# A change to a kernel

A Trainium2 kernel in raw Bass. Each change is traced through the code before it is run; then its result is given, and at the end why.

## The inputs

From the reference program:

~~~python
kernel_name = 'mk_gnn_preln_d4_gnn_r32_31c411'
~~~

The reference program's inputs, by name, type and shape:

~~~text
x: float32 [256, 512]
src: int32 [8192]
dst: int32 [8192]
edge_attr_20: float32 [8192, 20]
edge_attr_3: float32 [8192, 3]
edge_attr_64: float32 [8192, 64]
edge_type_8: int32 [8192]
edge_weight: float32 [8192]
L0_gnn_W: float32 [512, 512]
L0_gnn_b: float32 [512]
L1_gnn_W: float32 [512, 512]
L1_gnn_a_src: float32 [8, 64]
L1_gnn_a_dst: float32 [8, 64]
L1_gnn_et_emb: float32 [8, 8]
L1_gnn_ln_gamma: float32 [512]
L1_gnn_ln_beta: float32 [512]
L2_gnn_W_in2f_s: float32 [128, 128]
L2_gnn_W_in2f_v: float32 [128, 128]
L2_gnn_Wf1: float32 [20, 128]
L2_gnn_bf1: float32 [128]
L2_gnn_Wf2: float32 [128, 768]
L2_gnn_bf2: float32 [768]
L2_gnn_W1_s: float32 [256, 128]
L2_gnn_W1_v: float32 [256, 128]
L2_gnn_W2_s: float32 [128, 128]
L2_gnn_W2_v: float32 [128, 128]
L3_gnn_W1: float32 [1088, 512]
L3_gnn_b1: float32 [512]
L3_gnn_W2: float32 [512, 512]
L3_gnn_b2: float32 [512]
L3_gnn_W3: float32 [1024, 512]
L3_gnn_b3: float32 [512]
L3_gnn_W4: float32 [512, 512]
L3_gnn_b4: float32 [512]
L3_gnn_gamma: float32 [512]
L3_gnn_beta: float32 [512]
~~~

## The kernel

This version passes the check below. Parts that the changes do not touch are left out, as marked.

~~~python
from contextlib import ExitStack
import numpy as np
import concourse.bass as bass
from concourse import mybir
F32 = mybir.dt.float32
F32R = mybir.dt.float32r
BF16 = mybir.dt.bfloat16
I32 = mybir.dt.int32
U8 = mybir.dt.uint8
ALU = mybir.AluOpType
ACT = mybir.ActivationFunctionType
AX = mybir.AxisListType.X
P = 128
N = 256
NH = N // P
E = 8192
C = 512
KC = C // P
T = E // P
G = 4
GE = G * P
NG = T // G
HD = 8
F = 128
RBF = 20
LN_EPS = 1e-5
LOG2 = float(np.log(2.0))
Y0 = float(1.0 / np.sqrt(4.0 * np.pi))
# ... lines 29 to 34 left out
NQ = 16
# ... lines 36 to 42 left out
def gnn_stack(nc, d, out, layers=4):
    with ExitStack() as ctx:
        sems = {}
        def sem(name):
            if name not in sems:
                sems[name] = ctx.enter_context(nc.semaphore(name))
            return sems[name]
        def sb(name, shape, dt=F32):
            return ctx.enter_context(nc.sbuf_tensor(name, shape, dt))
# ... lines 52 to 54 left out
        PS = ctx.enter_context(nc.psum_tensor("PS", [P, 8 * BANK], F32))
        def bank(k, n=1):
            return PS[:, k * BANK:(k + n) * BANK]
        node_row = sb("node_row", [P, N])
        node_col = sb("node_col", [P, NH])
        ident = sb("ident", [P, P])
# ... lines 61 to 68 left out
        X = sb("X", [P, NH, C])
        Hn = sb("Hn", [P, NH, C])
        WN = sb("WN", [P, KC, C])
        LW_32 = under("LW_32", 8 * C, F32)
        HID = sb("HID", [P, 4, 2, GE], F32R)
        LW = LW_32[:].rearrange("p (k c) -> p k c", k=8)
        V = sb("V", [P, 4, C])
        U = sb("U", [P, 3584])
# ... lines 77 to 82 stand in the diff
        rs = sb("rs", [P, 4, NH])
        ST_16 = under("ST_16", 2 * NH * GE)
        ST = sb("ST", [P, 2, NH, GE], F32R)
        DT_16 = under("DT_16", 2 * NH * GE)
        DT = sb("DT", [P, 2, NH, GE], F32R)
# ... lines 88 to 90 left out
        TAB = sb("TAB", [P, 2, 2, NH, C], F32R)
# ... lines 92 to 101 left out
        WEA = sb("WEA", [P, 2, C], F32R)
# ... lines 103 to 105 left out
        EB = sb("EB", [P, 2, GE], F32R)
# ... lines 107 to 110 left out
        part = sb("part", [P, 2 * NH * HD])
# ... lines 112 to 123 left out
        W1sv = sb("W1sv", [P, 2, 2, F])
        W2sv = sb("W2sv", [P, 2, F])
# ... lines 126 to 156 left out
        hT = u(2048, KC, N)
        l1_t = u(2056, NH, C)
# ... lines 159 to 176 left out
        UA = [u(0, 2, C), u(1024, 2, C)]
        l3_buf = {"a": [u(m * GE, GE) for m in range(G)], "b": [u(2048 + k * C, C) for k in range(2)]}
        l2_agg = u(0, NH, 8, F)
        aggT = WN[:].rearrange("p a b -> p (a b)").rearrange("p (a b) -> p a b", a=8)
        SV = u(2048, 4, N)
        s2 = u(3072, 2, N)
        agg3 = u(0, NH, C)
        h3T = WF2_32[:].rearrange("p (a b) -> p a b", a=KC)
# ... lines 185 to 206 left out
        def soft_step(t):
# ... lines 208 to 220 stand in the diff
            if isinstance(g, int) and not 0 <= n < T:
# ... lines 222 to 249 left out
        def _(sp):
# ... lines 251 to 286 left out
                sp.wait_ge(sem("f_ev"), t + 1)
# ... lines 288 to 311 left out
            if layers > 2:
                def filter_load(t):
                    if t >= 4:
                        sp.wait_ge(sem("l2_msg"), t - 3)
# ... lines 316 to 327 left out
                for t in range(T):
                    if t >= 4:
                        filter_load(t)
                    if t == T // 2 and layers > 3:
                        sp.wait_ge(sem("f_w_ps"), (KP + 4) * G)
                        load(sp, LW, d["L3_W1ab"], "L3_W1ab")
                    late = loop_tile(t - 5)
# ... lines 335 to 346 stand in the diff
                for r in (64, 96):
# ... lines 348 to 358 left out
                sp.wait_ge(sem("l3_w2split"), 1)
# ... lines 360 to 368 stand in the diff
                      allow_small_or_imprecise_dtypes=True).then_inc(sem("iotas"), 1)
            pool.iota(node_col[:], [[P, NH]], base=0, channel_multiplier=1,
                      allow_small_or_imprecise_dtypes=True).then_inc(sem("iotas"), 1)
            pool.iota(part[:, 2:3].bitcast(I32), [[0, 1]], base=0, channel_multiplier=1).then_inc(sem("iotas"), 1)
# ... lines 373 to 377 left out
            def onehot_T(dst, row_, b, g):
                for h in range(NH):
# ... lines 380 to 385 stand in the diff
                        pool.wait_ge(sem("l1_hs_ps"), g * G - G)
                    onehot_T(ST, src_row, b, g).then_inc(sem("l1_st"), 1)
# ... lines 388 to 399 left out
                        pool.wait_ge(sem("l2_scat"), g * G - G)
# ... lines 401 to 409 left out
            if layers > 3:
                pool.wait_ge(sem("l1_mg_ps"), 1)
                pool.memset(f(EB[:]), 1.0).then_inc(sem("l3_eb"), 1)
        @block.scalar
        def _(act):
            chain = Chain(act, "act_chain")
            act.preload_act_table_set("natural_log_exp_and_others")
            def rsqrt_guess(tag, v, y):
                act.wait_ge(sem("rsqrt_v"), RSQRT.index(tag) + 1)
# ... lines 419 to 425 stand in the diff
                    act.activation(dst[:, 2 * q:2 * q + 2, :].rearrange("p a b -> p (a b)"), bank(k0 + q),
                                   ACT.Copy).then_inc(sem("turned"), 1)
            act.wait_ge(sem("in_idx_runs"), 16)
            act.activation(idx_bytes[:], idx_runs, ACT.Copy).then_inc(sem("idx_bytes"), 1)
            def sources(t0, t1):
                fl = lambda a: a.rearrange("p a b -> p (a b)")
                for t in range(t0, t1, G):
                    for j in range(t, t + G):
                        last = act.activation(fl(SN16[1][:, j:j + 1]), node_row16[:], ACT.Square,
                                              bias=src_neg[:, T // 2 + j:T // 2 + j + 1])
                    chain(last)
                    act.activation(fl(SN16[1][:, t:t + G]), fl(SN16[1][:, t:t + G]), ACT.Relu, bias=1.0,
                                   scale=-1.0).then_inc(sem("l0_sources"), 1)
# ... lines 439 to 476 left out
                act.activation(stage, filter_bank(t), ACT.Copy, scale=ew[:, t:t + 1]).then_inc(sem("f_ev"), 1)
# ... lines 478 to 483 left out
                act.wait_ge(sem("in_l2_weights"), 80)
# ... lines 485 to 534 left out
            if layers > 2:
# ... lines 536 to 540 left out
                    act.wait_ge(sem("turned_ps"), 2 * TURNS.index("n2") + k + 1)
                    act.activation(hT[:, :, k * P:(k + 1) * P], bank(3 + k).rearrange("p (a b) -> p a b", a=4),
                                   ACT.Copy).then_inc(sem("turned"), 1)
# ... lines 544 to 548 left out
                    act.wait_ge(sem("l2_msg"), t + 1)
                    act.wait_ge(sem("l2_outer"), t + 1)
                    if free:
                        act.wait_ge(sem("l2_scat"), t - 1)
                    act.activation(MSG[:, q, 0], l2_m[:, q, 0:8].rearrange("p a b -> p (a b)"),
                                   ACT.Copy).then_inc(sem("l2_hi"), 1)
                def outer(t, q, free):
# ... lines 556 to 558 left out
                    for k in range(3):
                        last = act.activation(l2_m[:, q, 2 + k], l2_m[:, q, 8], ACT.Copy,
                                              scale=Yv[:, bass.ds(t, 1), k])
# ... lines 562 to 573 left out
                for i in range(1, NG // 2 - 1):
                    group(i, 0, False, False)
# ... lines 576 to 587 stand in the diff
                act.preload_act_table_set("mish")
                transposed("n3", 3, h3T)
# ... lines 590 to 596 stand in the diff
                        act.wait_ge(sem("l3a_ps"), n + 1)
# ... lines 598 to 600 left out
                    else:
                        act.wait_ge(sem("l3b_x"), n + 1)
                        hi, x = MSG[:, j // 2, 0, j % 2 * C:(j % 2 + 1) * C], y
                        if n >= G:
                            act.wait_ge(sem("l3_scat"), n + 1 - G)
# ... lines 606 to 609 left out
                def body(g, p, steps=G, a=True):
                    for kind, n, j in l3_units(g, steps, a):
                        activated(kind, n, j, p)
                body(0, 0)
                body(1, 1)
                for i in range(1, NG // 2):
# ... lines 616 to 637 stand in the diff
                        m = pe.matmul(bank(k0 + h), xT[:, k, h * P:(h + 1) * P], w[:, w0 + k, :],
                                      start=start and k == 0, stop=stop and k == nk - 1)
                return m
# ... lines 641 to 662 left out
                    pe.wait_ge(sem("turned"), 2 * TURNS.index("n0") + 2)
# ... lines 664 to 708 left out
                    pe.wait_ge(sem("f_ev"), t)
                elif t >= 2:
                    pe.wait_ge(sem("f_ev"), t - 1)
# ... lines 712 to 721 left out
            if layers > 1:
# ... lines 723 to 725 left out
                    pe.wait_ge(sem("turned"), 2 * TURNS.index("n1") + q + 1)
# ... lines 727 to 731 left out
                pe.wait_ge(sem("in_l2_weights"), 80)
# ... lines 733 to 793 left out
                pe.wait_ge(sem("f_ev"), KP * G)
# ... lines 795 to 803 left out
                m.then_inc(sem("l1_den"), 1)
# ... lines 805 to 834 left out
# ... lines 835 to 842 stand in the diff
                    m.then_inc(sem("turned_ps"), 1)
                pe.wait_ge(sem("in_l2_weights"), 80)
                pe.wait_ge(sem("f_ev"), KT * G)
                for h in range(NH):
                    pe.wait_ge(sem("turned"), 2 * TURNS.index("n2") + h + 1)
# ... lines 848 to 851 left out
                def gather(t):
# ... lines 853 to 855 left out
                    if t >= 3:
                        pe.wait_ge(sem("l2_msg"), t - 2)
# ... lines 858 to 861 left out
                def scatter(t, g, b, j, start, stop):
# ... lines 863 to 865 left out
                    for h in range(NH):
                        for c in range(2):
# ... lines 868 to 873 stand in the diff
# ... lines 874 to 887 left out
                for i in range(1, NG // 2 - 1):
                    group(i, 0, False, False)
# ... lines 890 to 941 stand in the diff
# ... lines 942 to 951 left out
                def scatter(n, b, j):
                    pe.wait_ge(sem("l3b_lo"), n + 1)
                    first, last = isinstance(n, int) and n == 0, isinstance(n, int) and n == T - 1
                    for h in range(NH):
                        s = slice(j % 2 * C, (j % 2 + 1) * C)
# ... lines 957 to 973 stand in the diff
                        tile = l3_tile(g, m - 2)
                        if tile is not None:
                            if tile[1] == 0:
# ... lines 977 to 1014 stand in the diff
            tt, ts, stt, cp = dve.tensor_tensor, dve.tensor_scalar, dve.scalar_tensor_tensor, dve.tensor_copy
            def split(hi, lo, src):
                chain(cp(hi, src))
# ... lines 1018 to 1052 stand in the diff
                return last
# ... lines 1054 to 1060 left out
            chain(ts(part[:, 5:6].bitcast(I32), part[:, 2:3].bitcast(I32), 3, None, ALU.logical_shift_right))
            chain(cp(part[:, 0:2], part[:, 4:6].bitcast(I32)))
            chain(ts(part[:, 8:8 + NQ], node_row[:, 0:NQ], part[:, 1:2], None, ALU.is_equal))
# ... lines 1064 to 1069 stand in the diff
            chain(cp(dst_col[:], idx_raw[:, 1]))
# ... lines 1071 to 1085 left out
                dve.tensor_reduce(r_v, r_sq, AX, ALU.add).then_inc(sem("rsqrt_v"), 1)
# ... lines 1087 to 1089 left out
                dve.wait_ge(sem("rsqrt_y"), RSQRT.index("r2") + 1)
# ... lines 1091 to 1110 left out
            cp(rs[:, 0], bank(2)[:, 0:2 * NH:2]).then_inc(sem("rsqrt_v"), 1)
            dve.wait_ge(sem("rsqrt_y"), RSQRT.index("deg") + 1)
# ... lines 1113 to 1123 left out
            if layers > 1:
# ... lines 1125 to 1132 left out
                chain(stt(type_factor, bank(7).rearrange("p (t h) -> p t h", t=T), 1.0,
                          ew[:].unsqueeze(2).to_broadcast([P, T, HD]), ALU.add, ALU.mult))
# ... lines 1135 to 1142 stand in the diff
                dve.wait_ge(sem("f_split_hi"), 1)
                tt(WF2[:, 1], raw_f[:, 0], f(WF2[:, 0]), ALU.subtract).then_inc(sem("f_split"), 1)
                tt(BF2[32:33], raw_f[32:33, 1], f(BF2[32:33]), ALU.subtract).then_inc(sem("f_split"), 1)
                def filter_low(g):
                    hi, lo = filter_hid(g)
                    dve.wait_ge(sem("f_hi"), g + 1)
                    tt(lo, soft[g % 2], f(hi), ALU.subtract).then_inc(sem("f_lo"), 1)
# ... lines 1150 to 1269 left out
                tt(L[:], L[:], active, ALU.subtract).then_inc(sem("l1_shift"), 1)
                dve.wait_ge(sem("l1_p"), 1)
                split3(lambda k: P24[:, :, k], L[:], active).then_inc(sem("l1_p24"), 1)
                def message(t, b, j, wait):
# ... lines 1274 to 1278 left out
                    tt(l1_m[:, q].rearrange("p (a b) -> p a b", a=HD), bank(4 + q).rearrange("p (a b) -> p a b", a=HD),
                       p, ALU.mult).then_inc(sem("l1_msg"), 1)
# ... lines 1281 to 1286 stand in the diff
                    for j in range(G):
                        t = g * G + j
                        message(t, b, j, not (begin and j < 2))
                        if not (begin and j == 0):
# ... lines 1291 to 1296 stand in the diff
                    group(i, 0, False, False)
                    group(i, 1, False, False)
                group(NG // 2 - 1, 0, False, False)
# ... lines 1300 to 1321 stand in the diff
                    dve.wait_ge(sem("l2_tab"), h + 1)
                    last = stt(TAB[:, 0, 1, h], bank(5 + h), float(1.0 / np.sqrt(F)), f(TAB[:, 0, 0, h]),
# ... lines 1324 to 1341 left out
                    tt(m[:, 1], m[:, 1], w[:, 1], ALU.mult).then_inc(sem("l2_msg"), 1)
# ... lines 1343 to 1358 left out
                    group(i, 1, False, False)
# ... lines 1360 to 1391 stand in the diff
                raw = u(0, 3, C)
                chain(cp(WEA[:, 0], raw[:, 0]))
# ... lines 1394 to 1397 left out
                def features(g, b):
                    dve.wait_ge(sem("in_ea"), g * 32 + 32)
                    cp(EA[:, b], ea_raw).then_inc(sem("l3_ea_hi"), 1)
# ... lines 1401 to 1405 left out
                        dve.wait_ge(sem("l3a_ps"), g * G - G)
                    features(g, b)
                    onehot_T(ST, src_row, b, g)
                def onehots_D(g, b):
                    onehot_T(DT, dst_row, b, g).then_inc(sem("l3_onehots"), 1)
                def onehots_E(g, b, wait):
                    if wait:
                        dve.wait_ge(sem("l3_scat"), g * G - G)
# ... lines 1414 to 1417 left out
                onehots_D(0, 0)
# ... lines 1419 to 1426 stand in the diff
                    else:
                        c = slice(j % 2 * C, (j % 2 + 1) * C)
# ... lines 1429 to 1431 left out
                    tt(lo, l3_scratch(kind, n, j), f(hi), ALU.subtract).then_inc(sem(f"l3{kind}_lo"), 1)
                def biased(n, j):
                    dve.wait_ge(sem("l3b_ps"), n + 1)
                    tt(l3_scratch("b", n, j), l3_bank("b", n, j), B2[:], ALU.add).then_inc(sem("l3b_x"), 1)
                def body(g, p, nxt=True):
                    early = isinstance(g, int) and g < 2
                    for kind, n, j in l3_units(g, G, True):
                        if kind == "b":
                            biased(n, j)
                            continue
                        if n > LAG:
                            low("b", n - 1 - LAG, (j - 1 - LAG) % G, p)
                        low(kind, n, j, p)
                        if nxt and kind == "a" and j == 0:
                            onehots(g + 1, 1 - p, not (isinstance(g, int) and g == 0))
                        if nxt and kind == "a" and j == 1:
                            onehots_D(g + 1, 1 - p)
                        if kind == "a" and j == G - 1:
                            onehots_E(g, p, not early)
# ... lines 1451 to 1458 left out
                for kind, n, j in l3_units(NG, LAG, False):
# ... lines 1460 to 1487 stand in the diff
    "idx_rows": lambda a: np.stack([a["src"], a["dst"]]),
    "types": lambda a: np.repeat(a["edge_type_8"].reshape(T // NQ, NQ, P).transpose(1, 0, 2).reshape(NQ, E // NQ), HD, axis=0),
# ... lines 1490 to 1498 left out
    "emb": lambda a: np.tile(a["L1_gnn_et_emb"], (NQ, 1)),
# ... lines 1500 to 1534 left out
~~~

## The check

Each version is built for the chip and then run in the instruction-level simulator with its race detector on. The run must end, and the outputs must be finite and agree with the reference within bounds. A version can fail by a data race, a semaphore race, a deadlock, NaN or inf, wrong values, a read of memory that it has not written, or a refusal by the build. The simulator fills memory that was never written with NaN and refuses most reads of bytes that still belong to an earlier tile.

## Change 1, to the kernel above

~~~diff
--- before.py
+++ after.py
@@ -77,6 +77,7 @@
         stats = sb("stats", [P, NH, 6])
         mv = sb("mv", [P, NH, 2])
         mlog2 = sb("mlog2", [P, 1])
+        eps = sb("eps", [P, 1])
         a_col = sb("a_col", [P, 2, KC])
         l2_table = nc.dram_tensor("l2_filter_w", (T, P, C), F32, kind="Internal").ap()
         nt = sb("nt", [P, 2, NH, HD])
@@ -208,13 +209,14 @@
             return (KP + (t - 6) // 8, (t - 6) % 8) if t >= 6 and (t - 6) % 8 < 3 else None
         def low_group(t):
             return KP + t // 8 - 1 if t % 8 == 1 and t > 8 else None
+        turned_bank = (4, 7, 0, 1)
         def l2_bank(t):
             return bank((4, 5, 7)[t % 3])
         def hidden_bank(g):
             return bank(7)
-        RSQRT = ("n0", "r2", "deg", "n1", "n1o", "n2", "n3", "n3o")
+        RSQRT = ("n0", "r2", "deg", "n1", "n1o", "n2", "n3", "n3o0", "n3o1")
         NORMS = ("n0", "n1", "n2", "n3")
-        TURNS = ("n0", "n1", "n2", "n3", "n3a", "n3u")
+        TURNS = ("n0", "n1", "n2", "n3")
         LAG = 5
         def l3_tile(g, m):
             n = g * G + m - LAG
@@ -335,12 +337,12 @@
                     if late is not None:
                         filter_store(late)
             if layers > 3:
-                sp.wait_ge(sem("l1_out"), 1)
+                sp.wait_ge(sem("x_done"), 2)
                 load(sp, V[:, 0], row(d["L3_b3"]), "l3_vectors")
                 load(sp, V[:, 1], row(d["L3_b4"]), "l3_vectors")
                 load(sp, V[:, 2], row(d["L3_gamma"]), "l3_vectors")
                 load(sp, V[:, 3], row(d["L3_beta"]), "l3_vectors")
-                sp.wait_ge(sem("l2_out"), 1)
+                sp.wait_ge(sem("l2_ps"), NH)
                 load(sp, WN[:], d["L3_W2"], "L3_W2")
                 for r in range(2):
                     load(sp, u(0, 3, C)[64 * r:64 * r + 64, 0], d["W1c"], "l3_edge_weights")
@@ -360,9 +362,10 @@
                 load(sp, WN[:], d["L3_W4"], "L3_W4")
                 sp.wait_ge(sem("l3_tab_ps"), 2)
                 load(sp, LW, d["L3_W3"], "L3_W3")
-            sp.wait_ge(sem("x_done"), layers)
-            sp.dma_start(out, X[:]).then_inc(sem("out"), 16)
-            sp.wait_ge(sem("out"), 16)
+            for h in range(NH):
+                sp.wait_ge(sem("x_done"), 4 + h)
+                sp.dma_start(out[:, h], X[:, h]).then_inc(sem("out"), 16)
+            sp.wait_ge(sem("out"), 16 * NH)
         @block.gpsimd
         def _(pool):
             pool.iota(node_row[:], [[1, N]], base=0, channel_multiplier=0,
@@ -380,6 +383,11 @@
                     last = pool.tensor_scalar(dst[:, b, h], row_[:, g * GE:(g + 1) * GE], node_col[:, h:h + 1], None,
                                               ALU.is_equal)
                 return last
+            c = 1.0 / float(np.sqrt(2 * F))
+            pool.wait_ge(sem("in_l2_weights"), 80)
+            for w, scale in ((W1sv[:, 0, 0], c * Y0), (W1sv[:, 0, 1], c / float(np.sqrt(3.0))), (W1sv[:, 1, 0], c),
+                             (W1sv[:, 1, 1], c * Y0), (W2sv[:], 1.0 / float(np.sqrt(F)))):
+                pool.tensor_scalar(w, w, scale, None, ALU.mult).then_inc(sem("l2_scaled"), 1)
             if layers > 1:
                 def sources(g, b, wait):
                     if wait:
@@ -419,7 +427,13 @@
                 chain(act.activation(y, v, ACT.Ln))
                 act.activation(y, y, ACT.Exp, scale=-0.5).then_inc(sem("rsqrt_y"), 1)
             def norm(tag):
-                rsqrt_guess(tag, rs[:, 0], rs[:, 1])
+                act.wait_ge(sem("rsqrt_v"), RSQRT.index(tag) + 1)
+                chain(act.activation(rs[:, 1], mv[:, :, 1], ACT.Ln, bias=eps[:, 0:1]))
+                act.activation(rs[:, 1], rs[:, 1], ACT.Exp, scale=-0.5).then_inc(sem("rsqrt_y"), 1)
+            def norm_half(tag, h):
+                act.wait_ge(sem("rsqrt_v"), RSQRT.index(tag) + 1)
+                chain(act.activation(rs[:, 1, h:h + 1], mv[:, h, 1:2], ACT.Ln, bias=eps[:, 0:1]))
+                act.activation(rs[:, 1, h:h + 1], rs[:, 1, h:h + 1], ACT.Exp, scale=-0.5).then_inc(sem("rsqrt_y"), 1)
             def transposed(tag, k0, dst):
                 for q in range(2):
                     act.wait_ge(sem("turned_ps"), 2 * TURNS.index(tag) + q + 1)
@@ -576,12 +590,16 @@
                     group(i, 1, False, False)
                 group(NG // 2 - 1, 0, False, False)
                 group(NG // 2 - 1, 1, False, True)
-                act.wait_ge(sem("l2_aggT_ps"), 1)
+                act.wait_ge(sem("l2_scat"), T)
+                for k in range(2):
+                    act.activation(l2_agg[:, 1, 4 * k:4 * k + 4].rearrange("p a b -> p (a b)"), bank(2 + k),
+                                   ACT.Copy).then_inc(sem("l2_agg_act"), 1)
                 for k in (0, 3):
-                    act.activation(aggT[:, 2 * k:2 * k + 2].rearrange("p a b -> p (a b)"), bank(4 + k),
+                    act.wait_ge(sem("l2_aggT_ps"), k + 1)
+                    act.activation(aggT[:, 2 * k:2 * k + 2].rearrange("p a b -> p (a b)"), bank(turned_bank[k]),
                                    ACT.Copy).then_inc(sem("l2_aggT_act"), 1)
                 act.wait_ge(sem("l2_S_ps"), 1)
-                act.activation(s2[:, 0], bank(4)[:, 0:N], ACT.Softplus).then_inc(sem("l2_S_ln"), 1)
+                act.activation(s2[:, 0], bank(2)[:, 0:N], ACT.Softplus).then_inc(sem("l2_S_ln"), 1)
                 act.preload_act_table_set("natural_log_exp_and_others")
             if layers > 3:
                 norm("n3")
@@ -590,7 +608,7 @@
                 for w in range(2):
                     act.wait_ge(sem("l3_tab_ps"), w + 1)
                     for h in range(NH):
-                        act.activation(TAB[:, w, 0, h], bank((5, 1)[w] + h), ACT.Copy).then_inc(sem("l3_tab_hi"), 1)
+                        act.activation(TAB[:, w, 0, h], bank((1, 5)[w] + h), ACT.Copy).then_inc(sem("l3_tab_hi"), 1)
                 def activated(kind, n, j, p):
                     y = l3_scratch(kind, n, j)
                     if kind == "a":
@@ -616,22 +634,27 @@
                     body(i * 2, 0)
                     body(i * 2 + 1, 1)
                 body(NG, 0, steps=LAG, a=False)
-                transposed("n3a", 0, hT)
+                act.wait_ge(sem("l3_scat"), T)
+                act.activation(agg3[:, 1], bank(7), ACT.Copy).then_inc(sem("l3_agg_act"), 1)
+                act.wait_ge(sem("l3_turned_ps"), 2)
+                act.activation(hT[:, :, P:N], bank(1).rearrange("p (a b) -> p a b", a=KC),
+                               ACT.Copy).then_inc(sem("l3_hT_act"), 1)
                 for h in range(NH):
                     act.wait_ge(sem("l3_u_x"), h + 1)
                     act.activation(UA[0][:, h], UA[0][:, h], ACT.Mish).then_inc(sem("l3_u"), 1)
                 act.preload_act_table_set("natural_log_exp_and_others")
-                norm("n3o")
+                for h in range(NH):
+                    norm_half(f"n3o{h}", h)
         @block.tensor
         def _(pe):
             def transpose_nodes(tag, src, k0):
-                pe.wait_ge(sem("h_ready"), NORMS.index(tag) + 1)
-                for k in range(KC):
-                    for h in range(NH):
+                for h in range(NH):
+                    pe.wait_ge(sem("h_ready"), NORMS.index(tag) * NH + h + 1)
+                    for k in range(KC):
                         o = bank(k0 + k // 2)[:, (k % 2) * N + h * P:(k % 2) * N + h * P + P]
                         m = pe.transpose(o, src[:, h, k * P:(k + 1) * P], ident[:])
-                    if k % 2:
-                        m.then_inc(sem("turned_ps"), 1)
+                        if h and k % 2:
+                            m.then_inc(sem("turned_ps"), 1)
             def node_mm(k0, xT, w, nk=KC, w0=0, start=True, stop=True):
                 for h in range(NH):
                     for k in range(nk):
@@ -835,8 +858,8 @@
                 for t in range(KP * G, KT * G):
                     filter_tile(t)
             if layers > 2:
-                pe.wait_ge(sem("h_ready"), NORMS.index("n2") + 1)
-                for h in range(NH):
+                for h in range(NH):
+                    pe.wait_ge(sem("h_ready"), NORMS.index("n2") * NH + h + 1)
                     for k in range(4):
                         src = Hn[:, h, 0:F] if k == 0 else Hn[:, h, F + k - 1:C:3]
                         m = pe.transpose(bank(3 + h)[:, k * P:(k + 1) * P], src, ident[:])
@@ -868,6 +891,8 @@
                             m = both(bank(2 * h + c), EN[:, b, j, h * P:(h + 1) * P],
                                      MSG[:, j % 2, 0, c * C:(c + 1) * C], MSG[:, j % 2, 1, c * C:(c + 1) * C],
                                      start, stop)
+                        if stop and h == 0:
+                            m.then_inc(sem("l2_scat_h0"), 1)
                     m.then_inc(sem("l2_scat"), 1)
                 def group(i, b, first, last):
                     g = i * 2 + b
@@ -890,52 +915,66 @@
                     group(i, 1, False, False)
                 group(NG // 2 - 1, 0, False, False)
                 group(NG // 2 - 1, 1, False, True)
+                pe.wait_ge(sem("l2_msg"), T - 1)
+                pe.wait_ge(sem("f_ev"), T)
+                for h in range(NH):
+                    for k in range(4):
+                        src = X[:, h, 0:F] if k == 0 else X[:, h, F + k - 1:C:3]
+                        pe.matmul(bank(5 + h)[:, k * F:(k + 1) * F], ident[:], src, start=True, stop=False,
+                                  skip_group_check=True)
                 scatter(T - 1, NG - 1, 1, G - 1, False, True)
                 for h in range(NH):
-                    pe.wait_ge(sem("l2_agg"), h + 1)
                     for k in range(8):
-                        m = pe.transpose(bank(4 + k // 2)[:, (k % 2) * N + h * P:(k % 2) * N + h * P + P],
+                        if k % 4 == 0:
+                            pe.wait_ge(sem("l2_agg_act" if h else "l2_agg"), k // 4 + 1)
+                        m = pe.transpose(bank(turned_bank[k // 2])[:, (k % 2) * N + h * P:(k % 2) * N + h * P + P],
                                          l2_agg[:, h, k], ident[:])
-                m.then_inc(sem("l2_aggT_ps"), 1)
+                        if h and k % 2:
+                            m.then_inc(sem("l2_aggT_ps"), 1)
+                pe.wait_ge(sem("l2_scaled"), 5)
                 pe.wait_ge(sem("l2_aggT_act"), 1)
-                pe.wait_ge(sem("in_l2_weights"), 80)
                 for k in range(2):
-                    m = pe.matmul(bank(4)[:, 0:N], W1sv[:, 0, k], aggT[:, k], start=k == 0, stop=k == 1)
+                    m = pe.matmul(bank(2)[:, 0:N], W1sv[:, 0, k], aggT[:, k], start=k == 0, stop=k == 1)
                 m.then_inc(sem("l2_S_ps"), 1)
+                pe.wait_ge(sem("l2_aggT"), 2)
                 pe.wait_ge(sem("l2_aggT_act"), 2)
-                pe.wait_ge(sem("l2_aggT"), 1)
                 for c in range(3):
                     for k in range(2):
-                        m = pe.matmul(bank(5 + c)[:, 0:N], W1sv[:, 1, k], aggT[:, 2 + 3 * k + c],
+                        m = pe.matmul(bank(3 + c // 2)[:, c % 2 * N:c % 2 * N + N], W1sv[:, 1, k], aggT[:, 2 + 3 * k + c],
                                       start=k == 0, stop=k == 1)
-                m.then_inc(sem("l2_V_ps"), 1)
-                pe.wait_ge(sem("l2_SV"), 1)
-                pe.wait_ge(sem("in_l2_weights"), 80)
-                for h in range(NH):
-                    for k in range(4):
-                        m = pe.matmul(bank(h)[:, k * F:(k + 1) * F], SV[:, k, h * P:(h + 1) * P],
-                                      W2sv[:, min(k, 1)], start=True, stop=True)
-                m.then_inc(sem("l2_ps"), 1)
+                    m.then_inc(sem("l2_V_ps"), 1)
+                for k in range(4):
+                    pe.wait_ge(sem("l2_SV"), k + 1)
+                    for h in range(NH):
+                        m = pe.matmul(bank(5 + h)[:, k * F:(k + 1) * F], SV[:, k, h * P:(h + 1) * P],
+                                      W2sv[:, min(k, 1)], start=False, stop=True, skip_group_check=True)
+                        if k == 3:
+                            m.then_inc(sem("l2_ps"), 1)
             if layers > 3:
                 transpose_nodes("n3", Hn, 3)
                 pe.wait_ge(sem("turned"), 2 * TURNS.index("n3") + 2)
                 pe.wait_ge(sem("in_L3_W1ab"), 16)
-                node_mm(5, h3T, LW).then_inc(sem("l3_tab_ps"), 1)
-                node_mm(1, h3T, LW, w0=KC).then_inc(sem("l3_tab_ps"), 1)
-                def edge_in(g, b, m):
+                node_mm(1, h3T, LW).then_inc(sem("l3_tab_ps"), 1)
+                pe.wait_ge(sem("x_done"), 3)
+                node_mm(5, h3T, LW, w0=KC).then_inc(sem("l3_tab_ps"), 1)
+                def edge_src(g, b, m):
                     n = g * G + m
                     if m == 0:
                         pe.wait_ge(sem("l3_onehots"), g + 1)
                     if not (isinstance(n, int) and n < G):
                         pe.wait_ge(sem("l3a_y"), n + 1 - G)
                     s = slice(m * P, (m + 1) * P)
-                    for w, oh in enumerate((ST, DT)):
-                        for h in range(NH):
-                            for part in range(2):
-                                pe.matmul(bank(m), TAB[:, w, part, h, s], oh[:, b, h], start=w + h + part == 0,
-                                          stop=False)
+                    for h in range(NH):
+                        for part in range(2):
+                            pe.matmul(bank(m), TAB[:, 0, part, h, s], ST[:, b, h], start=h + part == 0, stop=False)
                     pe.matmul(bank(m), WEA[:, 0, s], EA[:, b], start=False, stop=False)
-                    pe.matmul(bank(m), WEA[:, 1, s], EB[:, b], start=False, stop=True).then_inc(sem("l3a_ps"), 1)
+                    pe.matmul(bank(m), WEA[:, 1, s], EB[:, b], start=False, stop=False)
+                def edge_dst(g, b, m):
+                    s = slice(m * P, (m + 1) * P)
+                    for h in range(NH):
+                        for part in range(2):
+                            i = pe.matmul(bank(m), TAB[:, 1, part, h, s], DT[:, b, h], start=False, stop=h + part == 2)
+                    i.then_inc(sem("l3a_ps"), 1)
                 def edge_hid(n, b, j):
                     if j == 0:
                         pe.wait_ge(sem("l3a_lo"), n + G)
@@ -957,17 +996,18 @@
                         m = both(bank(6 + h), EN[:, b, j, h * P:(h + 1) * P], MSG[:, j // 2, 0, s],
                                  MSG[:, j // 2, 1, s], first, last)
                     m.then_inc(sem("l3_scat"), 1)
+                def node_in(h, k0, k1):
+                    for k in range(k0, k1):
+                        pe.matmul(bank(4 + h), h3T[:, k, h * P:(h + 1) * P], LW[:, k, :], start=k == 0, stop=False)
                 def body(g, b, steps=G, a=True):
                     for m in range(steps):
                         if m == LAG:
                             pe.wait_ge(sem("in_L3_W3"), 16)
                             pe.wait_ge(sem("l3b_x"), T - G)
-                            for h in range(NH):
-                                for k in range(KC):
-                                    pe.matmul(bank(4 + h), h3T[:, k, h * P:(h + 1) * P], LW[:, k, :],
-                                              start=k == 0, stop=False)
+                            node_in(0, 0, KC)
                         if a:
-                            edge_in(g, b, m)
+                            edge_src(g, b, m)
+                            edge_dst(g, b, m)
                         tile = l3_tile(g, m)
                         if tile is not None:
                             edge_hid(tile[0], b if m < LAG - G else 1 - b, tile[1])
@@ -977,38 +1017,56 @@
                                 pe.wait_ge(sem("l3_en"), g)
                             scatter(tile[0], b if m - 2 < LAG - G else 1 - b, tile[1])
                 pe.wait_ge(sem("l3_ready"), 1)
-                body(0, 0)
+                edge_src(0, 0, 0)
+                edge_src(0, 0, 1)
+                pe.wait_ge(sem("l3_ready"), 2)
+                edge_dst(0, 0, 0)
+                edge_dst(0, 0, 1)
+                for m in range(2, G):
+                    edge_src(0, 0, m)
+                    edge_dst(0, 0, m)
                 body(1, 1)
                 for i in range(1, NG // 2):
                     body(i * 2, 0)
                     body(i * 2 + 1, 1)
                 body(NG, 0, steps=LAG + 2, a=False)
-                def transpose_any(tag, src, k0):
+                def turn(h, src):
                     for k in range(KC):
-                        for h in range(NH):
-                            o = bank(k0 + k // 2)[:, (k % 2) * N + h * P:(k % 2) * N + h * P + P]
-                            m = pe.transpose(o, src[:, h, k * P:(k + 1) * P], ident[:])
-                        if k % 2:
-                            m.then_inc(sem("turned_ps"), 1)
-                pe.wait_ge(sem("l3_agg"), 1)
-                transpose_any("n3a", agg3, 0)
-                pe.wait_ge(sem("turned"), 2 * TURNS.index("n3a") + 2)
-                for h in range(NH):
-                    for k in range(KC):
+                        m = pe.transpose(bank(h)[:, k * P:(k + 1) * P], src[:, h, k * P:(k + 1) * P], ident[:])
+                    m.then_inc(sem("l3_turned_ps"), 1)
+                def node_agg(h, k0, k1):
+                    for k in range(k0, k1):
                         m = pe.matmul(bank(4 + h), hT[:, k, h * P:(h + 1) * P], LW[:, KC + k, :],
                                       start=False, stop=k == KC - 1)
-                    m.then_inc(sem("l3_u_ps"), 1)
-                pe.wait_ge(sem("in_L3_W4"), 16)
-                for h in range(NH):
-                    pe.wait_ge(sem("l3_u"), h + 1)
-                    for k in range(KC):
-                        m = pe.transpose(bank(h)[:, k * P:(k + 1) * P], UA[0][:, h, k * P:(k + 1) * P], ident[:])
-                    m.then_inc(sem("turned_ps"), 1)
-                    pe.wait_ge(sem("turned"), 2 * TURNS.index("n3u") + h + 1)
-                    for k in range(KC):
+                    if k1 == KC:
+                        m.then_inc(sem("l3_u_ps"), 1)
+                def node_out(h, k0, k1):
+                    for k in range(k0, k1):
                         m = pe.matmul(bank(2 + h), hT[:, k, h * P:(h + 1) * P], WN[:, k, :],
                                       start=k == 0, stop=k == KC - 1)
-                    m.then_inc(sem("l3_out_ps"), 1)
+                    if k1 == KC:
+                        m.then_inc(sem("l3_out_ps"), 1)
+                node_in(1, 0, 2)
+                pe.wait_ge(sem("l3_agg"), 1)
+                turn(0, agg3)
+                pe.wait_ge(sem("l3_agg_act"), 1)
+                turn(1, agg3)
+                node_in(1, 2, KC)
+                pe.wait_ge(sem("l3_hT"), 1)
+                node_agg(0, 0, KC)
+                pe.wait_ge(sem("l3_hT_act"), 1)
+                node_agg(1, 0, 2)
+                pe.wait_ge(sem("l3_u"), 1)
+                turn(0, UA[0])
+                node_agg(1, 2, KC)
+                pe.wait_ge(sem("in_L3_W4"), 16)
+                pe.wait_ge(sem("l3_hT"), 2)
+                node_out(0, 0, 2)
+                pe.wait_ge(sem("l3_u"), 2)
+                turn(1, UA[0])
+                node_out(0, 2, KC)
+                pe.wait_ge(sem("l3_hT"), 3)
+                node_out(1, 0, KC)
         @block.vector
         def _(dve):
             chain = Chain(dve, "dve_chain")
@@ -1018,35 +1076,36 @@
                 return tt(lo, src, f(hi), ALU.subtract)
             def newton(y, v, t):
                 chain(tt(t, y, y, ALU.mult))
-                chain(tt(t, t, v, ALU.mult))
-                chain(ts(t, t, -0.5, 1.5, ALU.mult, ALU.add))
-                chain(tt(y, y, t, ALU.mult))
-            def moments(tag, src, counted=False):
-                if not counted:
-                    for h in range(NH):
-                        last = dve.bn_stats(stats[:, h], src[:, h])
-                    chain(last)
+                chain(stt(t, t, -0.5, v, ALU.mult, ALU.mult))
+                chain(stt(y, t, 1.5, y, ALU.add, ALU.mult))
+            def moments(tag, src):
+                for h in range(NH):
+                    last = dve.bn_stats(stats[:, h], src(h))
+                chain(last)
                 for h in range(NH):
                     last = dve.bn_aggr(mv[:, h], stats[:, h])
-                chain(last)
-                ts(rs[:, 0], mv[:, :, 1], LN_EPS, None, ALU.add).then_inc(sem("rsqrt_v"), 1)
+                last.then_inc(sem("rsqrt_v"), 1)
+                dve.wait_ge(sem("rsqrt_v"), RSQRT.index(tag) + 1)
+                ts(rs[:, 0], mv[:, :, 1], LN_EPS, None, ALU.add)
+            def rsqrt(tag, centred):
+                chain(centred)
                 dve.wait_ge(sem("rsqrt_y"), RSQRT.index(tag) + 1)
                 newton(rs[:, 1], rs[:, 0], rs[:, 2])
             def relu_norm(tag):
-                moments(tag, X)
-                for h in range(NH):
-                    last = ts(Hn[:, h], X[:, h], mv[:, h, 0:1], rs[:, 1, h:h + 1], ALU.subtract, ALU.mult)
-                chain(last)
-                ts(Hn[:], Hn[:], 0.0, None, ALU.max).then_inc(sem("h_ready"), 1)
-            def affine_norm(tag, src, gamma, beta, counted=False):
-                moments(tag, src, counted)
+                moments(tag, lambda h: X[:, h])
+                for h in range(NH):
+                    last = ts(Hn[:, h], X[:, h], mv[:, h, 0:1], 0.0, ALU.subtract, ALU.max)
+                rsqrt(tag, last)
+                for h in range(NH):
+                    ts(Hn[:, h], Hn[:, h], rs[:, 1, h:h + 1], None, ALU.mult).then_inc(sem("h_ready"), 1)
+            def affine_norm(tag, src, gamma):
+                moments(tag, lambda h: src[:, h])
                 for h in range(NH):
                     last = stt(src[:, h], src[:, h], mv[:, h, 0:1], gamma, ALU.subtract, ALU.mult)
-                chain(last)
-                for h in range(NH):
-                    last = stt(src[:, h], src[:, h], rs[:, 1, h:h + 1], beta, ALU.mult, ALU.add)
-                chain(last)
-                return tt(X[:], X[:], src, ALU.add)
+                rsqrt(tag, last)
+                for h in range(NH):
+                    last = stt(X[:, h], src[:, h], rs[:, 1, h:h + 1], X[:, h], ALU.mult, ALU.add)
+                return last
             def onehot_T(dst, row_, b, g):
                 for h in range(NH):
                     last = ts(dst[:, b, h], row_[:, bass.ds(g * GE, GE)], node_col[:, h:h + 1], None, ALU.is_equal)
@@ -1064,6 +1123,7 @@
             chain(ts(upper[:], upper[:], float(NQ), 1.0, ALU.mult, ALU.add))
             chain(ts(ident[:], node_row[:, 0:P], node_col[:, 0:1], None, ALU.is_equal))
             chain(dve.memset(mlog2[:], -LOG2))
+            chain(dve.memset(eps[:], LN_EPS))
             dve.wait_ge(sem("in_idx"), 16)
             chain(cp(src_col[:], idx_raw[:, 0]))
             ts(src_neg, src_col[:], -1.0, None, ALU.mult).then_inc(sem("src_neg"), 1)
@@ -1135,8 +1195,7 @@
             dve.wait_ge(sem("l0_ps"), 1)
             for h in range(NH):
                 last = stt(X[:, h], bank(h), dis[:, h:h + 1], X[:, h], ALU.mult, ALU.add)
-            chain(last)
-            ts(rs[:, 3], rs[:, 0], 0.0, None, ALU.mult).then_inc(sem("x_done"), 1)
+            last.then_inc(sem("x_done"), 1)
             dve.wait_ge(sem("x_done"), 1)
             if layers > 1:
                 relu_norm("n1")
@@ -1281,6 +1340,15 @@
                 def low(t, q):
                     dve.wait_ge(sem("l1_hi"), t + 1)
                     tt(MSG[:, q, 1, 0:C], l1_m[:, q], f(MSG[:, q, 0, 0:C]), ALU.subtract).then_inc(sem("l1_lo"), 1)
+                def denominators():
+                    dve.wait_ge(sem("l1_den"), 1)
+                    den = bank(2, NH).rearrange("p (n w) -> p n w", n=NH)[:, :, 0:3 * HD].rearrange(
+                        "p n (w h) -> p n h w", w=3)
+                    chain(dve.tensor_reduce(nt[:, 0], den, AX, ALU.add))
+                    chain(ts(nt[:, 0], nt[:, 0], 1e-10, None, ALU.add))
+                    chain(dve.reciprocal(nt[:, 0], nt[:, 0]))
+                def with_beta(beta):
+                    return tt(X[:], X[:], beta.unsqueeze(1).to_broadcast([P, NH, C]), ALU.add)
                 def group(i, b, first, last):
                     g = i * 2 + b
                     begin = first and b == 0
@@ -1291,6 +1359,11 @@
                             low(t - 1, (j - 1) % 2)
                         if low_group(t) is not None:
                             filter_low(low_group(t))
+                        if t == 13:
+                            denominators()
+                        if t == 15:
+                            dve.wait_ge(sem("in_l1_affine"), 32)
+                            chain(with_beta(V[:, 2]))
                 group(0, 0, True, False)
                 group(0, 1, False, False)
                 for i in range(1, NG // 2 - 1):
@@ -1300,22 +1373,14 @@
                 group(NG // 2 - 1, 1, False, True)
                 low(T - 1, 1)
                 filter_low(NG - 1)
-                dve.wait_ge(sem("l1_den"), 1)
-                den = bank(2, NH).rearrange("p (n w) -> p n w", n=NH)[:, :, 0:3 * HD].rearrange(
-                    "p n (w h) -> p n h w", w=3)
-                chain(dve.tensor_reduce(nt[:, 0], den, AX, ALU.add))
-                chain(ts(nt[:, 0], nt[:, 0], 1e-10, None, ALU.add))
-                chain(dve.reciprocal(nt[:, 0], nt[:, 0]))
                 dve.wait_ge(sem("l1_scat"), T)
                 for h in range(NH):
                     last = tt(l1_t[:, h].rearrange("p (a b) -> p a b", a=HD), bank(h).rearrange("p (a b) -> p a b", a=HD),
                               nt[:, 0, h].unsqueeze(2).to_broadcast([P, HD, C // HD]), ALU.mult)
                 chain(last)
                 chain(tt(l1_t, l1_t, Hn[:], ALU.add))
-                dve.wait_ge(sem("in_l1_affine"), 32)
-                affine_norm("n1o", l1_t, V[:, 1], V[:, 2]).then_inc(sem("x_done"), 1)
+                affine_norm("n1o", l1_t, V[:, 1]).then_inc(sem("x_done"), 1)
                 dve.wait_ge(sem("x_done"), 2)
-                ts(rs[:, 3], rs[:, 0], 0.0, None, ALU.mult).then_inc(sem("l1_out"), 1)
             if layers > 2:
                 relu_norm("n2")
                 for h in range(NH):
@@ -1360,32 +1425,36 @@
                 group(NG // 2 - 1, 0, False, False)
                 group(NG // 2 - 1, 1, False, True)
                 low(T - 1, 1)
-                dve.wait_ge(sem("l2_scat"), T)
-                c = 1.0 / float(np.sqrt(2 * F))
-                for h in range(NH):
-                    a = bank(2 * h, 2).rearrange("p (a b) -> p a b", a=8)
-                    for k0, k1, scale in ((0, 1, c * Y0), (1, 2, c / float(np.sqrt(3.0))), (2, 5, c), (5, 8, c * Y0)):
-                        last = ts(l2_agg[:, h, k0:k1], a[:, k0:k1], scale, None, ALU.mult)
-                    last.then_inc(sem("l2_agg"), 1)
-                dve.wait_ge(sem("l2_aggT_ps"), 1)
-                cp(aggT[:, 2:6].rearrange("p a b -> p (a b)"), bank(5, 2)).then_inc(sem("l2_aggT"), 1)
-                dve.wait_ge(sem("l2_V_ps"), 1)
-                for k in range(3):
-                    cp(SV[:, 1 + k], bank(5 + k)[:, 0:N])
+                dve.wait_ge(sem("l2_scat_h0"), 1)
+                for k in range(2):
+                    cp(l2_agg[:, 0, 4 * k:4 * k + 4].rearrange("p a b -> p (a b)"), bank(k)).then_inc(sem("l2_agg"), 1)
+                for k in range(1, 3):
+                    dve.wait_ge(sem("l2_aggT_ps"), k + 1)
+                    cp(aggT[:, 2 * k:2 * k + 2].rearrange("p a b -> p (a b)"),
+                       bank(turned_bank[k])).then_inc(sem("l2_aggT"), 1)
                 dve.wait_ge(sem("l2_S_ln"), 1)
                 ts(SV[:, 0], s2[:, 0], -LOG2, None, ALU.add).then_inc(sem("l2_SV"), 1)
-                dve.wait_ge(sem("l2_ps"), 1)
-                c = 1.0 / float(np.sqrt(F))
-                for h in range(NH):
-                    a = bank(h).rearrange("p (a b) -> p a b", a=4)
-                    stt(X[:, h, 0:F], a[:, 0], c, X[:, h, 0:F], ALU.mult, ALU.add)
-                    xv = X[:, h, F:C].rearrange("p (f i) -> p i f", i=3)
-                    last = stt(xv, a[:, 1:4], c, xv, ALU.mult, ALU.add)
+                for k in range(3):
+                    dve.wait_ge(sem("l2_V_ps"), k + 1)
+                    cp(SV[:, 1 + k], bank(3 + k // 2)[:, k % 2 * N:k % 2 * N + N]).then_inc(sem("l2_SV"), 1)
+                dve.wait_ge(sem("l2_ps"), NH)
+            if layers > 3:
+                def by_kind(a, k):
+                    return a[:, 0:F] if k == 0 else a[:, F:C].rearrange("p (f i) -> p i f", i=3)
+                moments("n3", lambda h: bank(5 + h))
+                for h in range(NH):
+                    for k in range(2):
+                        new = bank(5 + h).rearrange("p (a b) -> p a b", a=4)
+                        last = ts(by_kind(Hn[:, h], k), new[:, 1:4] if k else new[:, 0], mv[:, h, 0:1], 0.0,
+                                  ALU.subtract, ALU.max)
+                rsqrt("n3", last)
+                for h in range(NH):
+                    ts(Hn[:, h], Hn[:, h], rs[:, 1, h:h + 1], None, ALU.mult).then_inc(sem("h_ready"), 1)
+                for h in range(NH):
+                    new = bank(5 + h).rearrange("p (a b) -> p a b", a=4)
+                    cp(by_kind(X[:, h], 0), new[:, 0])
+                    last = cp(by_kind(X[:, h], 1), new[:, 1:4])
                 last.then_inc(sem("x_done"), 1)
-                dve.wait_ge(sem("x_done"), 3)
-                ts(rs[:, 3], rs[:, 0], 0.0, None, ALU.mult).then_inc(sem("l2_out"), 1)
-            if layers > 3:
-                relu_norm("n3")
                 dve.wait_ge(sem("in_L3_W2"), 16)
                 split(W2S[:, 0], W2S[:, 1], WN[:]).then_inc(sem("l3_w2split"), 1)
                 dve.wait_ge(sem("in_l3_edge_weights"), 64)
@@ -1419,8 +1488,8 @@
                 for w in range(2):
                     for h in range(NH):
                         dve.wait_ge(sem("l3_tab_hi"), w * NH + h + 1)
-                        last = tt(TAB[:, w, 1, h], bank((5, 1)[w] + h), f(TAB[:, w, 0, h]), ALU.subtract)
-                last.then_inc(sem("l3_ready"), 1)
+                        last = tt(TAB[:, w, 1, h], bank((1, 5)[w] + h), f(TAB[:, w, 0, h]), ALU.subtract)
+                    last.then_inc(sem("l3_ready"), 1)
                 def low(kind, n, j, p):
                     if kind == "a":
                         hi, lo = HT[:, p, 0, j], HT[:, p, 1, j]
@@ -1460,28 +1529,38 @@
                     biased(n, j)
                     low(kind, n, j, 0)
                 dve.wait_ge(sem("l3_scat"), T)
-                for h in range(NH):
-                    last = cp(agg3[:, h], bank(6 + h))
-                last.then_inc(sem("l3_agg"), 1)
-                dve.wait_ge(sem("in_l3_vectors"), 64)
-                for h in range(NH):
-                    tt(Hn[:, h], Hn[:, h], V[:, 1], ALU.add)
+                cp(agg3[:, 0], bank(6)).then_inc(sem("l3_agg"), 1)
+                def turned(h, n):
+                    dve.wait_ge(sem("l3_turned_ps"), n)
+                    cp(hT[:, :, h * P:(h + 1) * P],
+                       bank(h).rearrange("p (a b) -> p a b", a=KC)).then_inc(sem("l3_hT"), 1)
                 def bias(h):
                     dve.wait_ge(sem("l3_u_ps"), h + 1)
                     tt(UA[0][:, h], bank(4 + h), V[:, 0], ALU.add).then_inc(sem("l3_u_x"), 1)
-                def turned_u(h):
-                    dve.wait_ge(sem("turned_ps"), 2 * TURNS.index("n3u") + h + 1)
-                    cp(hT[:, :, h * P:(h + 1) * P], bank(h).rearrange("p (a b) -> p a b", a=KC)).then_inc(sem("turned"), 1)
-                bias(0)
-                bias(1)
-                turned_u(0)
-                turned_u(1)
-                for h in range(NH):
+                def normed(h):
+                    v, y, w = rs[:, 0, h:h + 1], rs[:, 1, h:h + 1], rs[:, 2, h:h + 1]
+                    r = RSQRT.index(f"n3o{h}") + 1
                     dve.wait_ge(sem("l3_out_ps"), h + 1)
                     chain(tt(UA[1][:, h], bank(2 + h), Hn[:, h], ALU.add))
-                    last = dve.bn_stats(stats[:, h], UA[1][:, h])
-                chain(last)
-                affine_norm("n3o", UA[1], V[:, 2], V[:, 3], counted=True).then_inc(sem("x_done"), 1)
+                    chain(dve.bn_stats(stats[:, h], UA[1][:, h]))
+                    dve.bn_aggr(mv[:, h], stats[:, h]).then_inc(sem("rsqrt_v"), 1)
+                    dve.wait_ge(sem("rsqrt_v"), r)
+                    ts(v, mv[:, h, 1:2], LN_EPS, None, ALU.add)
+                    chain(stt(UA[1][:, h], UA[1][:, h], mv[:, h, 0:1], V[:, 2], ALU.subtract, ALU.mult))
+                    dve.wait_ge(sem("rsqrt_y"), r)
+                    newton(y, v, w)
+                    stt(X[:, h], UA[1][:, h], y, X[:, h], ALU.mult, ALU.add).then_inc(sem("x_done"), 1)
+                dve.wait_ge(sem("in_l3_vectors"), 64)
+                turned(0, 1)
+                for h in range(NH):
+                    tt(Hn[:, h], Hn[:, h], V[:, 1], ALU.add)
+                with_beta(V[:, 3])
+                bias(0)
+                turned(0, 3)
+                bias(1)
+                turned(1, 4)
+                normed(0)
+                normed(1)
 _INS = {
     "x": lambda a: a["x"].reshape(NH, P, C).transpose(1, 0, 2),
     "idx_cols": lambda a: np.stack([a["src"].reshape(T, P).T, a["dst"].reshape(T, P).T], 1),
~~~

### Trace

**1. The diff, hunk by hunk.**
- Setup: adds `eps`. `turned_bank = (4, 7, 0, 1)`. `RSQRT` gets `n3o0`, `n3o1`. `TURNS` loses two tags.
- SP: L3 vector loads wait `x_done` 2, the `WN` load waits `l2_ps` 2, and the output is stored per half at `x_done` 4 and 5.
- Pool: scales `W1sv`, `W2sv` in place, `l2_scaled` +5.
- Act: `norm` reads `mv` with bias `eps`; `norm_half`; copies of banks 2, 3 into `l2_agg[:, 1]`; `turned_bank` copies; S read in bank 2; tables read from banks (1, 5); new L3 tail.
- PE: `transpose_nodes` has h outermost, `h_ready` counts halves; `l2_scat_h0`; identity matmuls of `X` into banks 5, 6; S in bank 2, V in banks 3, 4, W2 onto banks 5, 6; edge split into src/dst; new L3 tail.
- DVE: shorter `newton`, new `moments`/`rsqrt`; denominators and beta move into L1 groups; n3 statistics come from PSUM; new L3 tail.

**2. Norm counters.** `rsqrt_v` gets one count per tag, and the order n0, r2, deg, n1, n1o, n2, n3, n3o0, n3o1 matches the list. For n3o0 Act waits 8, for n3o1 it waits 9. `relu_norm` gives `h_ready` two counts: n0 1–2, n1 3–4, n2 5–6; the n3 code in the L3 block gives 7–8. PE waits `NORMS.index(tag) * NH + h + 1`, so n2 waits 5, then 6. These agree.

`eps` is set by `chain(dve.memset(eps[:], LN_EPS))` in the DVE preamble, while Act reads it only after a later `rsqrt_v`. It is written before it is read.

**3. Arithmetic of the norms.** `newton`: t = y², then (t·-0.5)·v, then (t+1.5)·y, the same step as before. `ts(Hn.., mean, 0.0, subtract, max)` followed by a multiply with a positive rsqrt equals the old ReLU of the product. `rs[:, 0]` is written before `centred`, and `chain(centred)` precedes `newton`. No fault here.

**4. L1 moves.** g = 3 covers t = 12..15, so t = 13 and t = 15 are each met once, at i = 1, b = 1. `with_beta(V[:, 2])` adds beta to `X`, after n1 has read `X`; the final `stt(X.., rs, X)` adds the normed part. The sum is the old one. Where PE raises `l1_den` relative to its groups, and where SP loads the affine vectors, is left out; no finding rests on those.

**5. Pool scaling.** Five instructions, five counts; PE waits `l2_scaled` 5 before `W1sv` is read. `W1sv[:, 0, 0]` gets c·Y0 for k = 0, `[:, 0, 1]` c/√3 for k = 1, `[:, 1, 0]` c for slots 2–4 and `[:, 1, 1]` c·Y0 for slots 5–7. These are the removed DVE scales. `W2sv` gets 1/√F, formerly applied on evacuation. Values match.

**6. L2 tail: bank reuse before the identity matmuls.** Does PE write bank 5 or 6 while something still reads them? `l2_bank` gives t = 61 → bank 5, t = 62 → 7, t = 63 → 4. `pe.wait_ge(sem("l2_msg"), T - 1)` covers t = 62, hence 61. `f_ev` 64 covers all filter evictions. `X` was finished before n2's `h_ready`. The order holds as far as it is printed.

**7. L2 tail: what the identity matmuls leave behind.** The lines are
`pe.matmul(bank(5 + h)[:, k * F:(k + 1) * F], ident[:], src, start=True, stop=False, skip_group_check=True)`
for k = 0..3. A bank is 512 fp32 and F = 128, so all four column blocks lie in one bank, on all four quadrants. The Trainium skill's PSUM page says a matmul with `first_mm` clears the written-bits, not the data, over the whole 2 KiB bank on the quadrants written, then sets its own columns.

By hand for bank 5:
- k = 0: clears all, sets columns 0–127.
- k = 1: clears all, including 0–127, sets 128–255.
- k = 2: clears all, sets 256–383.
- k = 3: clears all, sets 384–511.

At the end the data of all four blocks is X, but only columns 384–511 carry the bit. Do later lines read the first three blocks before adding? The next writes there are
`m = pe.matmul(bank(5 + h)[:, k * F:(k + 1) * F], SV[:, k, ...], W2sv[:, min(k, 1)], start=False, stop=True, skip_group_check=True)`.
With the bit clear, a matmul without `first_mm` overwrites. So k = 0, 1, 2 replace X by the update alone; only k = 3 gives X plus update. `skip_group_check=True` keeps the group check from objecting. Bank 6 behaves alike.

Does another matmul restore the bits of banks 5 and 6 in between? The printed code between them writes banks 0–3 (scatter) and 4, 7, 0, 1 (turning), then 2, 3, 4. None touches 5 or 6.

**8. Consequence.** DVE then runs `moments("n3", lambda h: bank(5 + h))` and copies `new[:, 0]` and `new[:, 1:4]` into `X`. The scalar block and two of the three vector components lose the residual from layers 0 and 1. Those `X` values are finite, feed n3 and the final `out`. The removed code added `X[:, h, 0:F]` and `xv` explicitly, so 384 of 512 channels differ by the whole earlier state. No NaN follows, since the variance plus `eps` stays positive.

**9. The V and SV banks.** c = 0 and c = 1 both land in bank 3 (`3 + c // 2`), with `l2_V_ps` raised after each c. DVE at k = 0 waits 1 and copies `bank(3)[:, 0:N]`, while PE may be writing columns 256–511 of bank 3 for c = 1. The bytes are disjoint, but the PSUM page says that two engines in the same bank × quadrant at once collide, whichever columns they touch. DVE first waits `l2_S_ln`, so an overlap depends on timing; nothing orders the two. This is a possible bank conflict.

**10. Other L2 reuse.** Turning into bank 0 at k = 4 waits `l2_agg` 2, so both copies of banks 0, 1 are done. S in bank 2 follows `l2_agg_act` 2. Bank 4 for c = 2 follows `l2_aggT_act` 1. The `WN` reload waits `l2_ps` 2, after the last read of `aggT`. These close.

**11. L3.** `node_mm(5, ..)` waits `x_done` 3, raised after the last read of banks 5, 6. Tables come from banks (1, 5), matching Act and DVE. In `edge_dst`, `stop=h + part == 2` is true only at h = 1, part = 1, the last matmul. `l3_ready` reaches 1 for the source table and 2 for the destination table, matching the PE waits. In the tail `l3_turned_ps` runs 1 (agg h 0), 2 (agg h 1), 3 and 4 (u halves), and DVE waits 1, 3, 4 while Act waits 2. `node_in` opens bank 4 + h with one `start` for the whole bank, so no bits are lost there. `x_done` reaches 4 and 5 for the stores.

**12. Weighing.** The cleared bits in banks 5 and 6 act on every schedule, and finite wrong outputs follow. The bank 3 overlap in step 9 is a possible fault that depends on timing and on the check counting disjoint columns; if counted, it would be met earlier. The certain one ranks first: the forecast is wrong values.

Verdict before the run: it gives wrong values (chance of passing: 5 in 100).

### Result

The version failed with a data race.

~~~text
PsumBankConflict: PSUM bank conflict (core 0): DVE READ(PS) and the earlier PE WRITE(PS) both use PSUM bank 3, partitions 0-31, and nothing orders them: the earlier instruction is PE instruction #3206 and engine DVE is only synchronized with PE instructions through #3204.
Prior Instruction I-6183 :  PE Matmult out=[dt.float32@PS_set+1792:[[4096, 128], [1, 256]]] in=[dt.float32@WN_set+1536:[[2048, 128], [1, 256]], dt.float32@W1sv_set+384:[[512, 128], [1, 128]]] start_tensor_calc=False stop_tensor_calc=True tile_size=(128, 128) tile_position=(0, 0)  update:S[l2_V_ps]++1
Current Instruction I-10027 : DVE TensorCopy wait:S[l2_V_ps]>=1 out=[dt.float32@U_set+2304:[[3584, 128], [1, 256]]] in=[dt.float32@PS_set+1536:[[4096, 128], [1, 256]]]  update:S[l2_SV]++1
~~~

## Trying a fix

Step 9 found it: PE #3206 writes bank 3 at PS+1792 for c = 1, while the DVE copy of PS+1536, ordered only through #3204, reads it. Each component needs its own bank; 3, 4 and 7 are free. Step 7's cleared bits need one start per bank.

~~~diff
--- before.py
+++ after.py
@@ -921,5 +921,5 @@
                     for k in range(4):
                         src = X[:, h, 0:F] if k == 0 else X[:, h, F + k - 1:C:3]
-                        pe.matmul(bank(5 + h)[:, k * F:(k + 1) * F], ident[:], src, start=True, stop=False,
+                        pe.matmul(bank(5 + h)[:, k * F:(k + 1) * F], ident[:], src, start=k == 0, stop=False,
                                   skip_group_check=True)
                 scatter(T - 1, NG - 1, 1, G - 1, False, True)
@@ -941,5 +941,5 @@
                 for c in range(3):
                     for k in range(2):
-                        m = pe.matmul(bank(3 + c // 2)[:, c % 2 * N:c % 2 * N + N], W1sv[:, 1, k], aggT[:, 2 + 3 * k + c],
+                        m = pe.matmul(bank((3, 4, 7)[c])[:, 0:N], W1sv[:, 1, k], aggT[:, 2 + 3 * k + c],
                                       start=k == 0, stop=k == 1)
                     m.then_inc(sem("l2_V_ps"), 1)
@@ -1437,5 +1437,5 @@
                 for k in range(3):
                     dve.wait_ge(sem("l2_V_ps"), k + 1)
-                    cp(SV[:, 1 + k], bank(3 + k // 2)[:, k % 2 * N:k % 2 * N + N]).then_inc(sem("l2_SV"), 1)
+                    cp(SV[:, 1 + k], bank((3, 4, 7)[k])[:, 0:N]).then_inc(sem("l2_SV"), 1)
                 dve.wait_ge(sem("l2_ps"), NH)
             if layers > 3:
~~~

Each l2_V_ps count now releases a bank that PE does not write again before l2_SV reaches 4. Bank 7 is emptied before l2_aggT 2, which PE awaits. With one start per bank, the later identity blocks overwrite and set their bits, so the W2 products add. No count or space changes. The race stopped the run before layer 3, so a fault in its rewritten tail could still show. Chance of passing: 77 in 100.

The patched version passed the check.

The pass confirms that separate banks remove the reported conflict. The patch cures it and keeps the copy of each V component beside the next one's matmuls, so of the change's layout it gives up only the packing of two components into bank 3. "Each component needs its own bank" is too strong: a wait for the later c = 1 count would also order the pair, with less overlap. The `start=k == 0` hunk was not tested alone, so it is not proven, and the patched version was not run on a chip.

## Why change 1 failed

The deciding rule is on the Trainium skill's PSUM page: PSUM is guarded by bank and quadrant, not by address.

The code removed by the change was protected twice: `bank(5 + c)` gave each c its own bank, and one increment followed all three. A chip could be harmed too: if the accesses coincide, the page reports a `PSUM_COLLISION` error and wrong data for the reader.

The trace in hindsight. Step 9 named the exact pair of accesses and wrote "nothing orders the two", and step 12 added correctly that the overlap, if counted, would be met earlier. Step 12 still ranked it second because an overlap "depends on timing and on the check counting disjoint columns". Neither doubt held. The check includes a race detector, which needs only missing order, and the page that step 9 cited says disjoint columns still collide. The `l2_S_ln` wait gives no order: PE raises `l2_S_ps` before any V matmul. The conflict stands at the first copy of V, while output values are compared only after the run has ended.

Steps 7 and 8 claim a second fault in the identity matmuls. The PSUM page supports it, but no run showed its effect: the first version stopped before its values were compared, and the patched version, with `start=k == 0`, no longer has it.

To carry over. When a change packs two PSUM results into one bank on the same quadrants and also signals each result separately, check that something orders the reader of the first and the writes of the second, in either direction, because disjoint columns do not separate two engines. An unordered pair of this kind is a certain finding for a race detector, and it is met before any comparison of outputs.
